# A change to a kernel

A Trainium2 kernel in raw Bass. Each change is traced through the code before it is run; then its result is given, and at the end why.

## The inputs

From the reference program:

~~~python
kernel_name = 'mk_prb_d1_jaxref_r8_3ebd5c'
~~~

The reference program's inputs, by name, type and shape:

~~~text
L0_attn_hidden_states: float32 [16, 512, 128]
L0_attn_Wq: float32 [128, 128]
L0_attn_bq: float32 [128]
L0_attn_Wk: float32 [128, 128]
L0_attn_bk: float32 [128]
L0_attn_Wv: float32 [128, 128]
L0_attn_bv: float32 [128]
L0_attn_Wo: float32 [128, 128]
L0_attn_bo: float32 [128]
L0_attn_rel_k: float32 [41, 8]
L0_attn_rel_v: float32 [41, 8]
L0_ffn_g1: float32 [128]
L0_ffn_g2: float32 [128]
L0_ffn_Wq: float32 [128, 128]
L0_ffn_Wkc: float32 [32, 128]
L0_ffn_Wvc: float32 [32, 128]
L0_ffn_Wo: float32 [128, 128]
L0_ffn_Wr: float32 [8, 128]
L0_ffn_expert_bias: float32 [8]
L0_ffn_sW1: float32 [128, 128]
L0_ffn_sW2: float32 [128, 128]
L0_ffn_sW3: float32 [128, 128]
L0_ffn_eW1: float32 [8, 128, 128]
L0_ffn_eW2: float32 [8, 128, 128]
L0_ffn_eW3: float32 [8, 128, 128]
~~~

## The kernel

This version passes the check below. Parts that the changes do not touch are left out, as marked.

~~~python
import math
from contextlib import ExitStack
import concourse.bass as bass
from concourse import mybir
F32 = mybir.dt.float32
BF16 = mybir.dt.bfloat16
ALU = mybir.AluOpType
ACT = mybir.ActivationFunctionType
AX = mybir.AxisListType
P = 128
B, S, E = 16, 512, 128
NT = S // P
H, HD = 16, 8
# ... lines 14 to 16 left out
FAR = 2 * MAX_REL
# ... lines 18 to 23 left out
G = H // 2
# ... lines 25 to 33 left out
NJ = 4
WARM = 20
V_COLS = 24 * (NJ - 1) + 32
PART_STORES = 16 * 3 * PARTS
UNITS = NT * H // NJ
PLACES = (0, 2, 1, 3)
def head_of(u, i):
    return u % 4 ^ i // 2
def spot(u, i):
    return (2 * (u % 2) + i) if i < 2 else (6 - 2 * (u % 2) + i - 2)
# ... lines 44 to 49 stand in the diff
JOBS += PREP
JOBS.sort(key=lambda job: job[0])
OF_ROW_BEFORE = [(0, "probs", j) for j in range(NJ)] + [(u, "features", n) for u in (0, 4) for n in range(2)]
OF_ROW_BEFORE += [(9, "out", n) for n in range(2)]
def of_row(b):
    def part(job):
        if job in PREP:
            return b + LEAD < B
        return b < B and (b > 0 or job not in OF_ROW_BEFORE) if b >= 0 and job not in OF_ROW_BEFORE else 0 < b <= B
    return [job for job in JOBS if part(job)]
# ... lines 60 to 70 stand in the diff
def attend(nc, w, scr):
    with ExitStack() as ctx:
        def sb(name, shape, dt=F32):
            return ctx.enter_context(nc.sbuf_tensor("a_" + name, shape, dt))
        def ps(name, banks=1):
            return ctx.enter_context(nc.psum_tensor("a_bank_" + name, [P, banks, 512], F32))
        def sem(name):
            return ctx.enter_context(nc.semaphore("a_s_" + name))
        ident = sb("ident", [P, P])
        wo = sb("wo", [P, E])
        v_bias = sb("v_bias", [P, NE, E])
        feat_w = sb("feat_w", [P, FC, P])
# ... lines 83 to 102 left out
        feat_t = sb("feat_t", [P, FC - 1, P])
        last_t = sb("last_t", [P, NT, P])
        inv_t, moved_t = sb("inv_t", [P, NT, P]), sb("moved_t", [P, NT, P])
        y_in = sb("y_in", [P, NT, E])
        o_sb = sb("o_sb", [P, NT, E])
        wq, wk, wv = (sb(n, [P, P]) for n in ("wq", "wk", "wv"))
        qk_bias, bias_q, left_less = sb("qk_bias", [P, 4]), sb("bias_q", [P, 1]), sb("left_less", [P, 1])
        relx = sb("relx", [P, H, FAR])
        bo = sb("bo", [P, E])
        X = sb("x", [P, NT, E])
        XNT = sb("xnt", [P, S])
        stats, mv, rstd, pows = sb("stats", [P, NT, 6]), sb("mv", [P, NT, 2]), sb("rstd", [P, NT]), sb("pows", [P, 2])
        T = [sb(f"t{n}", [P, S]) for n in range(3)]
        rest = [sb("rest0", [P, S]), T[1], T[2]]
        SP = [[sb(f"sp{n}{c}", [P, S], BF16) for c in range(PARTS)] for n in range(3)]
# ... lines 118 to 125 stand in the diff
        STACK = [(n, par, group) for n in range(3) for par in range(2) for group in range(PARTS)]
        SPREAD = [0, 0, 0, 2, 2, 2, 2, 2, 2, 1, 2, 2, 1, 0, 0, 0]
        QK_IN = 16 * len(STACK)
        left_in, win_left, win_band, win_ok = sem("left_in"), sem("win_left"), sem("win_band"), sem("win_ok")
        qk_in, win_in = [sem(f"qk_in{s}") for s in range(2)], sem("win_in")
# ... lines 131 to 138 stand in the diff
        far_ok, both_ok = sem("far_ok"), sem("both_ok")
        y_ld, y_ok, y_st = sem("y_ld"), sem("y_ok"), sem("y_st")
        pool = sem("pool")
        room, go = sem("room"), sem("go")
        prep_in, prep_ok, x_in = sem("prep_in"), sem("prep_ok"), sem("x_in")
        stats_ok, mv_ok, rstd_add, rstd_ok, x_less, xn_ok = (sem(n) for n in (
            "stats_ok", "mv_ok", "rstd_add", "rstd_ok", "x_less", "xn_ok"))
        hi_ok, rest_ok, mid_ok, lo_ok = ([sem(f"{n}{c}") for c in range(3)] for n in ("hi_ok", "rest_ok", "mid_ok", "lo_ok"))
        t2_ok = sem("t2_ok")
        out_xn, out_sp, out_qr, out_0 = sem("out_xn"), sem("out_sp"), sem("out_qr"), sem("out_0")
        bo_ok = sem("bo_ok")
        def need(eng, sm, b, per_row, c):
            value = b * per_row + c
            if not (isinstance(value, int) and value <= 0):
                eng.wait_ge(sm, value)
        def job_done(eng, b, job):
            need(eng, pt_ps, jobs_before(b, job), 1, 1)
        def bank_free(eng, b, job):
            need(eng, pt_ev[bank_of(job)], jobs_before(b, job, bank_of(job)), 1, 0)
        def job_read(eng, b, job):
            need(eng, pt_ev[bank_of(job)], jobs_before(b, job, bank_of(job)), 1, 1)
# ... lines 160 to 170 left out
        def _(sp):
# ... lines 172 to 176 left out
            sp.dma_start(ident[:], w["ident"]).then_inc(ident_in, 16)
# ... lines 178 to 180 left out
            for dst, src in ((wo[:], w["wo"]), (v_bias[:], w["v_edges"]),
                             (feat_w[:], w["feat_w"]), (keep[:], w["keep"]), (band[:], w["band"]),
                             (beyond[:], w["beyond"]),
                             (flat[:, 0:FC * P].rearrange("p (c e) -> p c e", e=P), w["feat_last"]),
# ... lines 185 to 208 left out
            def read_features(b, u):
# ... lines 210 to 220 left out
                if not (isinstance(b, int) and b == 0 and u == 5):
                    job_done(sp, b, (u - 1, "features", 1))
# ... lines 223 to 226 left out
            def prep(b, u):
# ... lines 228 to 237 left out
                if u == 12 and n + 1 < B:
                    job_done(sp, b, (3, "xt", 0))
                    sp.wait_ge(out_xn, 16 * n + 16)
                    load_x(n + 1)
                if u in (11, 12, 15):
                    store_qr(b, (11, 12, 15).index(u))
# ... lines 244 to 247 left out
            def store_qr(b, t):
                n, u = b + LEAD, (10, 11, 14, 15)[t]
                for hf in range(2):
                    job_read(sp, b, (u, "qr", hf))
# ... lines 252 to 260 left out
            def row(b, s, m, first=False, tail=False, lead=False):
                last = isinstance(b, int) and b == B - 1
                for u in range(12 if tail else UNITS):
# ... lines 264 to 275 left out
                    if not tail and not last and u == 3:
                        need(sp, s_ps, b, 2 * UNITS, 0)
# ... lines 278 to 281 left out
                    if not tail and not last:
                        done = sum(SPREAD[:u])
# ... lines 284 to 287 left out
                    if not first and u == 11:
                        sp.wait_ge(y_ok, b * 2 + 2)
# ... lines 290 to 296 left out
                    sp.wait_ge(exp_ok, b * 4 * UNITS + 4 * u + 4)
                    for i in (0, 2):
                        at = PROBS_AT[t % 2] + (i * H + head_of(u, i) * NJ) * QBLK * WIN
                        own = probs[u % 4][:, PLACES.index(i), t * P + i * QBLK:]
# ... lines 301 to 304 left out
            for sm, start in ((y_st, 16), (y_ok, 2)):
                sp.sem_inc(sm, start)
            for u in range(UNITS):
# ... lines 308 to 320 left out
            sp.dma_start(scr["qr"][B * NT, 0:1, 0:1], ident[0:1, 0:1]).then_inc(margin_out, 16)
# ... lines 322 to 327 left out
        def _(pe):
# ... lines 329 to 331 left out
            def prep(b, u):
# ... lines 333 to 335 left out
                for job in PREP:
                    if job[0] != u:
                        continue
                    bank = b_pt[bank_of(job)][:, 0]
                    bank_free(pe, b, job)
                    if job[1] == "xt":
                        pe.wait_ge(xn_ok, n + 1)
                        for t in range(NT):
                            ins = nc.tensor.transpose(bank[:, t * P:(t + 1) * P], X[:, t, :], ident[:])
                    elif job[1] in ("q", "k"):
                        job_read(pe, b, (3, "xt", 0))
                        ins = nc.tensor.matmul(bank, (wq if job[1] == "q" else wk)[:], XNT[:], start=True, stop=True)
                    elif job[1] == "v":
                        for t in range(NT):
                            ins = nc.tensor.matmul(bank[:, t * P:(t + 1) * P], XNT[:, t * P:(t + 1) * P], wv[:],
                                                   start=True, stop=True)
                    else:
                        job_read(pe, b, (5, "q", 0))
                        if job[2] == 0:
                            bank_free(pe, b, (u, "qr", 1))
                        t, hf = (10, 11, 14, 15).index(u), job[2]
                        rows_of = slice(hf * HALF, hf * HALF + HALF)
                        ins = nc.tensor.matmul(bank[:, 0:G * FAR], T[0][rows_of, t * P:(t + 1) * P],
                                               relx[rows_of, hf::2, :], start=True, stop=True)
                    ins.then_inc(pt_ps, 1)
            def scores(b, u, pair, s):
                need(pe, exp_ok, b, 4 * UNITS, 4 * (u - 1) + pair[1] + 1)
                pe.sem_inc(go, 1)
                for right in range(2):
                    for p in pair:
# ... lines 366 to 372 left out
                        for g in range(NJ):
                            half = (NJ * g + head_of(u, i)) // 2
                            ins = nc.tensor.matmul(b_s[g * QBLK:(g + 1) * QBLK, p, a:z],
                                                   Q[s][par:par + ROWS, half, at:at + QBLK],
                                                   keys[s][par:par + ROWS, half, a:z], start=a == 0, stop=z == S,
                                                   skip_group_check=True)
                ins.then_inc(s_ps, 1)
            def transpose(b, u, j):
                job = (u, "probs", j)
                bank_free(pe, b, job)
                pe.wait_ge(exp_ok, b * 4 * UNITS + 4 * (u - 1) + j + 1)
                for t in range(NT):
                    ins = nc.tensor.transpose(b_pt[bank_of(job)][:, 0, t * P:(t + 1) * P],
                                              probs[(u - 1) % 4][:, j, MAX_REL + t * P:MAX_REL + (t + 1) * P],
                                              ident[:])
                ins.then_inc(pt_ps, 1)
            def attended(b, u, s):
                t, hh = u // 4, u % 4
                after = (b, u + 2) if u < UNITS - 2 else (b + 1, 0)
                if u % 2 == 0:
                    for j in range(4):
# ... lines 394 to 400 stand in the diff
                    edge = EDGES.index(P if kt < t else 0)
                    for j in range(NJ):
                        out = b_o[32 * j:32 * j + 32, 0, t * P:(t + 1) * P].rearrange("p (a i q) -> p a i q", a=2, q=QBLK)
                        ins = nc.tensor.matmul(out, V[s][:, V_SLOTS.index((edge, kt)), j, hh * 24:hh * 24 + 32],
                                               blocks[:, :, :, kt * P + j * QBLK:kt * P + (j + 1) * QBLK],
                                               start=first, stop=False, skip_group_check=True)
                    first = False
                ins.then_inc(av_ps, 1)
            def features(b, u):
                job, nxt = (u, "features", 0), (u, "features", 1)
                flat = feat[:].rearrange("p h f -> p (h f)")
                pe.wait_ge(feat_ok, b * NT + u // 4 - 1)
                bank_free(pe, b, job)
                for c in range(FC - 1):
                    ins = nc.tensor.transpose(b_pt[bank_of(job)][:, 0, c * P:(c + 1) * P],
                                              flat[:, c * P:(c + 1) * P], ident[:])
                ins.then_inc(pt_ps, 1)
                bank_free(pe, b, nxt)
                ins = nc.tensor.transpose(b_pt[bank_of(nxt)][:, 0, 0:P], flat[:, (FC - 1) * P:], ident[:])
                ins.then_inc(pt_ps, 1)
            def weigh(b, u):
# ... lines 422 to 433 stand in the diff
                for n in range(2):
                    job = (9, "out", n)
                    bank_free(pe, b, job)
                    for t in (2 * n, 2 * n + 1):
                        ins = nc.tensor.matmul(b_pt[bank_of(job)][:, 0, (t % 2) * P:(t % 2 + 1) * P],
                                               o_sb[:, t, :], wo[:], start=True, stop=True)
                    ins.then_inc(pt_ps, 1)
            def row(b, s, m, first=False, tail=False, lead=False):
                if lead:
                    for u in range(UNITS):
                        prep(b, u)
                    pe.wait_ge(const_ok, N_CONST_OK)
                    return
                for u in range(10 if tail else UNITS):
                    if u == 0 and not tail:
                        pe.wait_ge(qk_in[s], m * QK_IN + QK_IN)
                    for pair in ((0, 1), (2, 3)):
                        if not tail:
                            scores(b, u, pair, s)
# ... lines 453 to 465 stand in the diff
                        features(b, u)
                    if u == 9 and not first:
                        project(b)
                    prep(b, u)
            for u in range(UNITS):
                prep(-LEAD, u)
            rows(pe, row)
        @block.vector
        def _(v):
# ... lines 475 to 483 left out
            def prep(b, u):
# ... lines 485 to 497 left out
                if u == 5:
                    job = (5, "q", 0)
                    job_done(v, b, job)
                    need(v, rest_ok[0], n, 1, 0)
                    v.wait_ge(prep_ok, 3)
                    nc.vector.tensor_scalar(T[0][:], b_pt[bank_of(job)][:, 0, :], Q_SCALE, bias_q[:], ALU.mult, ALU.add
                                            ).then_inc(pt_ev[bank_of(job)], 1)
# ... lines 505 to 514 left out
            nc.vector.tensor_tensor(v_bias[:], v_bias[:], v_in[:, 0:1, :].to_broadcast([P, NE, E]),
                                    ALU.add).then_inc(const_ok, 1)
            nc.vector.tensor_tensor(feat_w[:], feat_w[:], flat[:, 0:FC * P].rearrange("p (c e) -> p c e", e=P),
                                    ALU.subtract).then_inc(const_ok, 1)
            for u in range(UNITS):
                prep(-LEAD, u)
            def add_window(u, pair):
                t = u // 4
                first, last = t == 0 and pair == 0, t == NT - 1 and pair == 1
                for k, n in ((0, 1), (1, 1)) if first or last else ((0, 2),):
# ... lines 525 to 531 left out
                    ins = nc.vector.tensor_tensor(near, near, bass.AP(own.tensor, own.offset, [own.ap[0], [step, n], [1, z - a]]),
                                                  ALU.add)
                return ins
            def sum_moved(b, t, units):
                v.sem_inc(sum_ok, 1)
                for i in range(NQB):
                    a, z = (t * P - MAX_REL, t * P) if i == 0 else (t * P, t * P + i * QBLK - MAX_REL)
                    if a >= 0:
                        nc.vector.tensor_reduce(moved[:, t, i, units], all_probs[:, units, PLACES.index(i), MAX_REL + a:MAX_REL + z],
                                                AX.X, ALU.add)
            def read_probs(b, u, j):
                job = (u, "probs", j)
                job_done(v, b, job)
                need(v, av_ps, b, UNITS, (u - 1) // 2 * 2 - 2)
                nc.vector.tensor_copy(probs_t[(u - 1) // 2 % 2][:, spot(u - 1, PLACES[j]), :], b_pt[bank_of(job)][:, 0, :]
                                      ).then_inc(pt_ev[bank_of(job)], 1)
            def row(b, s, m, first=False, tail=False, lead=False):
                if lead:
                    for u in range(UNITS):
                        prep(b, u)
                    return
                for u in range(10 if tail else UNITS):
                    for pair in range(2):
                        if not tail:
                            v.wait_ge(s_ps, b * 2 * UNITS + 2 * u + pair + 1)
# ... lines 557 to 560 left out
                            need(v, exp_ok, b, 4 * UNITS, 4 * (u - 1) + 2 * pair + 2)
                            v.wait_ge(add_ok, b * 2 * UNITS + 2 * u + pair + 1)
# ... lines 563 to 566 left out
                    if u % 4 == 1 and not (first if u == 1 else tail):
                        t = (u // 4 - 1) % NT
                        need(v, exp_ok, b, 4 * UNITS, 4 * (u - 1))
                        sum_moved(b, t, slice(2, 4))
                        need(v, wide_ok, b, 2 * NT, 2 * (u // 4 - 1))
                        nc.vector.reciprocal(inv[:], sums[:, t].rearrange("p i h -> p (i h)")).then_inc(inv_ok, 1)
                    if u % 4 == 3 and not tail:
                        need(v, exp_ok, b, 4 * UNITS, 4 * (u - 1))
                        need(v, wide_ok, b, 2 * NT, 2 * (u // 4 + 1 - NT))
                        sum_moved(b, u // 4, slice(0, 2))
                    if u % 4 == 0 and not (first if u < 8 else tail):
                        job = (u, "features", 1)
                        t = (u // 4 - 2) % NT
                        job_done(v, b, job)
                        if t == 0:
                            need(v, w_ps, b, NT, 0)
                            need(v, att_ok, b, 1, 0)
                        nc.vector.tensor_copy(last_t[:, t], b_pt[bank_of(job)][:, 0, 0:P]).then_inc(pt_ev[bank_of(job)], 1)
# ... lines 585 to 595 stand in the diff
                        v.wait_ge(bo_ok, b)
                        nc.vector.tensor_tensor(y_in[:, 2:4, :], y_in[:, 2:4, :],
                                                b_pt[bank_of(job)][:, 0, 0:2 * P].rearrange("p (t e) -> p t e", e=E),
                                                ALU.add).then_inc(pt_ev[bank_of(job)], 1)
                        job_read(v, b, job)
                        v.sem_inc(y_ok, 1)
                    prep(b, u)
            rows(v, row)
        @block.scalar
        def _(act):
            act.wait_ge(prep_in, 16 * 5)
            act.wait_ge(prep_ok, 3)
            def read_qr(b, u, t):
                n = b + LEAD
                for hf in range(2):
                    job = (u, "qr", hf)
                    bank = b_pt[bank_of(job)][:, 0, 0:G * FAR].rearrange("p (h r) -> p h r", r=FAR)
                    job_done(act, b, job)
                    need(act, out_qr, n, 16 * NT, 16 * 2 * (t // 2))
                    need(act, out_0, n, 16 * NQB, 0)
                    nc.scalar.activation(QR0[:, t, hf::2], bank[:, :, 0], ACT.Copy)
                    nc.scalar.activation(QR[t % 2][:, hf::2, :], bank, ACT.Copy).then_inc(pt_ev[bank_of(job)], 1)
            def high(n, k):
                need(act, out_sp, n, PART_STORES, 0)
                nc.scalar.activation(SP[k][0][:], T[k][:], ACT.Copy).then_inc(hi_ok[k], 1)
            def middle(n, k):
                act.wait_ge(rest_ok[k], n + 1)
                nc.scalar.activation(SP[k][1][:], rest[k][:], ACT.Copy).then_inc(mid_ok[k], 1)
            def prep(b, u):
# ... lines 625 to 627 left out
                if u == 3:
                    job = (3, "xt", 0)
                    job_done(act, b, job)
                    nc.scalar.activation(XNT[:], b_pt[bank_of(job)][:, 0, :], ACT.Copy).then_inc(pt_ev[bank_of(job)], 1)
                if u == 6:
                    job = (6, "k", 0)
                    job_done(act, b, job)
                    need(act, lo_ok[1], n, 1, 0)
                    nc.scalar.activation(T[1][:], b_pt[bank_of(job)][:, 0, :], ACT.Identity, bias=qk_bias[:, 1:2]
                                         ).then_inc(pt_ev[bank_of(job)], 1)
                    job_read(act, b, (5, "q", 0))
                    high(n, 0)
                if u == 7:
                    job_read(act, b, (6, "k", 0))
# ... lines 642 to 647 left out
                if u in (10, 11, 14, 15):
                    read_qr(b, u, (10, 11, 14, 15).index(u))
                if u in (12, 13, 14):
                    middle(n, u - 12)
                if u == 13:
                    job = (13, "v", 0)
                    job_done(act, b, job)
# ... lines 655 to 657 left out
                    nc.scalar.activation(v_in[:], b_pt[bank_of(job)][:, 0, :].rearrange("p (t e) -> p t e", e=E), ACT.Copy
                                         ).then_inc(pt_ev[bank_of(job)], 1)
            for u in range(UNITS):
                prep(-LEAD, u)
            def read_probs(b, u, j):
                job = (u, "probs", j)
                job_done(act, b, job)
                need(act, av_ps, b, UNITS, (u - 1) // 2 * 2 - 2)
                nc.scalar.activation(probs_t[(u - 1) // 2 % 2][:, spot(u - 1, PLACES[j]), :], b_pt[bank_of(job)][:, 0, :], ACT.Copy
                                     ).then_inc(pt_ev[bank_of(job)], 1)
            def row(b, s, m, first=False, tail=False, lead=False):
                if lead:
                    for u in range(UNITS):
# ... lines 671 to 674 left out
                for u in range(10 if tail else UNITS):
                    t = u // 4
                    for pair in range(2):
# ... lines 678 to 681 left out
                        act.wait_ge(max_ok, b * 2 * UNITS + 2 * u + pair + 1)
                        need(act, p_out[u % 4], b, 32 * NT, 32 * t)
                        if u % 4 == 0:
                            need(act, inv_ok, b, NT, t + 1 - NT)
                        for j in (2 * pair, 2 * pair + 1):
                            if u > 3 or u == 3 and not first:
                                job_done(act, b, (u - 3, "probs", j))
                            elif not first:
                                job_done(act, b - 1, (u + UNITS - 3, "probs", j))
# ... lines 691 to 701 stand in the diff
                        need(act, w_ps, b, NT, u // 4 - 2)
                        nc.scalar.activation(feat_t[:], b_pt[bank_of(job)][:, 0, :].rearrange("p (c q) -> p c q", q=P),
                                             ACT.Copy).then_inc(pt_ev[bank_of(job)], 1)
                    if u == 9 and not first:
                        job = (9, "out", 0)
                        job_done(act, b, job)
                        act.wait_ge(att_ok, b)
                        nc.scalar.activation(o_sb[:, 0:2, :], b_pt[bank_of(job)][:, 0, 0:2 * P]
                                             .rearrange("p (t e) -> p t e", e=E), ACT.Copy
                                             ).then_inc(pt_ev[bank_of(job)], 1)
                    prep(b, u)
            rows(act, row)
        @block.gpsimd
        def _(g):
# ... lines 716 to 718 left out
            def prep(b, step):
# ... lines 720 to 722 left out
                if step == 0:
                    g.wait_ge(mv_ok, n + 1)
                    nc.gpsimd.tensor_tensor(rstd[:], mv[:, :, 1], pows[:, 0:1].to_broadcast([P, NT]), ALU.add
# ... lines 726 to 748 left out
            def make_v(b, kt, s):
                if kt == 0:
                    job_read(g, b - LEAD, (13, "v", 0))
                    need(g, av_ps, b, UNITS, -UNITS)
                for e in range(NE):
                    if (e, kt) not in V_SLOTS:
                        continue
                    one = V[s][:, V_SLOTS.index((e, kt))]
                    part, (sj, nj) = one.ap[0], one.ap[1]
                    out = bass.AP(one.tensor, one.offset, [part, [sj, nj], [32, NJ], [1, HD]])
                    ins = nc.gpsimd.tensor_tensor(out, v_in[:, kt, :].rearrange("p (j h d) -> p j h d", j=NJ, d=HD),
                                                  v_bias[:, e, :].rearrange("p (j h d) -> p j h d", j=NJ, d=HD), ALU.add)
                if kt == NT - 1:
                    ins.then_inc(v_ok, 1)
            def make_feature(b, t):
# ... lines 764 to 766 left out
                if t == 3:
                    job_done(g, b + 1, (0, "features", 1))
                elif not (isinstance(b, int) and b == 0 and t == 0):
                    job_done(g, b, (4 * t + 4, "features", 1))
                nc.gpsimd.tensor_tensor(inv_wide[:], inv[:].rearrange("p (h o) -> p h o", o=1).to_broadcast([P, H, HD]),
                                        ones[:], ALU.mult).then_inc(wide_ok, 1)
                for i, units, heads in ((0, slice(0, 4), slice(0, 4)), (2, slice(0, 4, 2), slice(1, 4, 2)),
                                        (2, slice(1, 4, 2), slice(0, 4, 2))):
# ... lines 775 to 784 left out
                for k in range(4):
                    g.wait_ge(pool, at + k + 1)
                    nc.gpsimd.tensor_tensor(left[:, :, 0:n], left[:, :, 0:n], left[:, :, n:2 * n], ALU.add).then_inc(pool, 1)
# ... lines 788 to 790 left out
                nc.gpsimd.tensor_tensor(feat[:, :, 0:1], left[:, :, 0:1], left[:, :, 1:2], ALU.add).then_inc(feat_ok, 1)
            def make_window(b, t, s):
# ... lines 793 to 798 left out
                need(g, max_ok, b, 2 * UNITS, 8 * (t - 1))
# ... lines 800 to 808 left out
                nc.gpsimd.tensor_tensor(own[:, :, 0:places], own[:, :, 0:places], left_win, ALU.add).then_inc(win_ok, 1)
            def row(b, s, m, first=False, tail=False, lead=False):
# ... lines 811 to 819 left out
                if tail:
# ... lines 821 to 823 left out
                    nc.gpsimd.tensor_tensor(y_in[:], y_in[:], bo[:].rearrange("p (o e) -> p o e", o=1)
                                            .to_broadcast([P, NT, E]), ALU.add).then_inc(bo_ok, 1)
                    add_out(b)
                    return
                for t in range(NT):
                    if t < NT - 1:
                        make_window(b, t + 1, s)
                    elif not last:
# ... lines 832 to 836 left out
                    if t == 1 and not first:
                        g.wait_ge(y_ld, b * 16)
                        nc.gpsimd.tensor_tensor(y_in[:], y_in[:], bo[:].rearrange("p (o e) -> p o e", o=1)
                                                .to_broadcast([P, NT, E]), ALU.add).then_inc(bo_ok, 1)
                    if t or not first:
                        make_feature(b - 1 if t == 0 else b, (t - 1) % NT)
                    if not last and t < 2:
                        for kt in (2 * t, 2 * t + 1):
                            make_v(b + 1, kt, 1 - s)
                    if t == 2 and not first:
                        add_out(b)
# ... lines 848 to 854 stand in the diff
                nc.gpsimd.tensor_tensor(o_sb[:], o_sb[:], inv_t[:], ALU.mult).then_inc(att_ok, 1)
            def add_out(b):
                job_read(g, b, (9, "out", 0))
                g.wait_ge(bo_ok, b)
                nc.gpsimd.tensor_tensor(y_in[:, 0:2, :], y_in[:, 0:2, :], o_sb[:, 0:2, :], ALU.add).then_inc(y_ok, 1)
            rows(g, row)
H2, D2 = 4, 32
MIX_JOBS = [(u, "probs", j) for u in range(NT) for j in range(H2)]
MIX_OLD = [(0, "probs", j) for j in range(H2)] + [(1, "inv", 0), (3, "out", 0)]
MIX_NEW = [(1, "nx", 0), (2, "q", 0), (2, "k", 0), (3, "v", 0)]
# ... lines 865 to 867 left out
def mix_jobs_before(b, job, bank=None):
    def count(jobs):
        return sum(bank is None or MIX_JOBS.index(x) % 2 == bank for x in jobs)
# ... lines 871 to 873 left out
    earlier = MIX_JOBS[:MIX_JOBS.index(job)]
    if isinstance(b, int):
        return sum(count(of_row(n)) for n in range(-1, b)) + count([x for x in earlier if x in of_row(b)])
    return b * count(MIX_JOBS) + count(of_row(-1)) - count(MIX_OLD) + count(earlier)
def mix(nc, w, scr):
    with ExitStack() as ctx:
        def sb(name, shape, dt=F32):
            return ctx.enter_context(nc.sbuf_tensor("m_" + name, shape, dt))
        def ps(name, banks=1):
            return ctx.enter_context(nc.psum_tensor("m_bank_" + name, [P, banks, 512], F32))
        def sem(name):
            return ctx.enter_context(nc.semaphore("m_s_" + name))
        ident, wq, wk, wo = (sb(n, [P, P]) for n in ("ident", "wq", "wk", "wo"))
# ... lines 887 to 907 left out
        b_s = ps("s", H2)
        b_pt = [ps(f"pt{n}") for n in range(2)]
        b_o = [ps(f"o{s}") for s in range(2)]
        const_in, const_ok = sem("const_in"), sem("const_ok")
        N_IN = 16 * 6
        xn_in, sq_ok, ms_ok, rms_ok, nx_ok = sem("xn_in"), sem("sq_ok"), sem("ms_ok"), sem("rms_ok"), sem("nx_ok")
        s_ps, max_ok, exp_ok = sem("s_ps"), sem("max_ok"), sem("exp_ok")
        pt_ps, pt_ev = sem("pt_ps"), [sem("pt_ev0"), sem("pt_ev1")]
        av_ps, inv_ok, wide_ok, att_ok = sem("av_ps"), sem("inv_ok"), sem("wide_ok"), sem("att_ok")
        xo_in, xo_out = sem("xo_in"), sem("xo_out")
        def need(eng, sm, b, per_row, c):
            value = b * per_row + c
            if not (isinstance(value, int) and value <= 0):
                eng.wait_ge(sm, value)
        def bank_of(job):
            return MIX_JOBS.index(job) % 2
        def job_done(eng, b, job):
            need(eng, pt_ps, mix_jobs_before(b, job), 1, 1)
        def bank_free(eng, b, job):
            need(eng, pt_ev[bank_of(job)], mix_jobs_before(b, job, bank_of(job)), 1, 0)
        def job_read(eng, b, job):
            need(eng, pt_ev[bank_of(job)], mix_jobs_before(b, job, bank_of(job)), 1, 1)
# ... lines 930 to 941 left out
        def _(sp):
            for dst, src in ((ident[:], w["ident"]), (wq[:], w["m_wq"]), (wk[:], w["m_wk"]), (wo[:], w["m_wo"]),
# ... lines 944 to 947 left out
            def row(b, s, kind):
                own, old, new = parts(kind)
# ... lines 950 to 952 left out
                if old:
                    need(sp, xo_out, b, 16, 0)
                    sp.dma_start(xo[:], scr["xn"][b - 1]).then_inc(xo_in, 16)
                    job_read(sp, b, (3, "out", 0))
# ... lines 957 to 960 left out
        def _(pe):
            pe.wait_ge(const_in, N_IN)
            def small(b, s, u, what):
                job = (u, what, 0)
                bank = b_pt[bank_of(job)]
                bank_free(pe, b, job)
                if what == "inv":
                    pe.wait_ge(wide_ok, b + 1)
                    for t in range(NT):
                        ins = nc.tensor.transpose(bank[:, 0, t * P:(t + 1) * P],
                                                  inv_wide[:, t].rearrange("p h d -> p (h d)"), ident[:])
                elif what == "nx":
                    need(pe, nx_ok, b, 1, 2)
                    for t in range(NT):
                        ins = nc.tensor.transpose(bank[:, 0, t * P:(t + 1) * P], nx[:, t, :], ident[:])
                elif what in ("q", "k"):
                    job_read(pe, b, (1, "nx", 0))
                    ins = nc.tensor.matmul(bank[:, 0, :], (wq if what == "q" else wk)[:], nx_t[:], start=True, stop=True)
                elif what == "v":
                    for t in range(NT):
                        ins = nc.tensor.matmul(bank[:, 0, t * D2:(t + 1) * D2], nx_t[:, t * P:(t + 1) * P], wv[:],
                                               start=True, stop=True)
                else:
                    pe.wait_ge(att_ok, b + 1)
                    for t in range(NT):
                        ins = nc.tensor.matmul(bank[:, 0, t * P:(t + 1) * P], att_t[:, t, :], wo[:], start=True, stop=True)
                ins.then_inc(pt_ps, 1)
            def attended(b, u, s):
                after = (b, u + 1) if u < NT - 1 else (b + 1, 0)
                for j in (2, 3):
                    job_read(pe, after[0], (after[1], "probs", j))
                if u == 0:
                    need(pe, att_ok, b, 1, 0)
                for kt in range(NT):
                    for h in range(H2):
                        ins = nc.tensor.matmul(b_o[s][32 * h:32 * h + 32, 0, u * P:(u + 1) * P], V[s][:, kt, :],
                                               probs_t[u % 2][:, h, kt * P:(kt + 1) * P],
                                               start=kt == 0, stop=kt == NT - 1, skip_group_check=True)
                ins.then_inc(av_ps, 1)
            def row(b, s, kind):
                own, old, new = parts(kind)
                for u in range(NT):
                    if u == 0 and own:
                        for job in ((2, "q", 0), (2, "k", 0), (3, "v", 0)):
                            job_read(pe, b - 1, job)
                    for pair in ((0, 1), (2, 3)):
# ... lines 1007 to 1012 left out
                        if (own and u) or (old and not u):
                            for j in pair:
                                job = (u, "probs", j)
                                bank_free(pe, b, job)
                                pe.wait_ge(exp_ok, b * 4 * NT + 4 * (u - 1) + j + 1)
                                for t in range(NT):
                                    ins = nc.tensor.transpose(b_pt[bank_of(job)][:, 0, t * P:(t + 1) * P],
                                                              probs[:, j, t * P:(t + 1) * P], ident[:])
                                ins.then_inc(pt_ps, 1)
                    if u > 1 and own:
                        attended(b, u - 2, s)
                    elif u < 2 and old:
                        attended(b - 1, u + NT - 2, 1 - s)
                    for what, at, wanted in (("inv", 1, old), ("nx", 1, new), ("q", 2, new), ("k", 2, new),
                                             ("v", 3, new), ("out", 3, old)):
# ... lines 1028 to 1031 left out
        def _(v):
# ... lines 1033 to 1035 left out
            def row(b, s, kind):
                own, old, new = parts(kind)
                for u in range(NT):
                    for pair in range(2):
# ... lines 1040 to 1044 left out
                        if (own and u) or (old and not u):
                            job = (u, "probs", 2 * pair + 1)
                            job_done(v, b, job)
                            need(v, av_ps, b, NT, u - 2)
                            nc.vector.tensor_copy(probs_t[(u - 1) % 2][:, 2 * pair + 1, :], b_pt[bank_of(job)][:, 0, :]
                                                  ).then_inc(pt_ev[bank_of(job)], 1)
                        if u == 1 and pair == 0 and new:
# ... lines 1052 to 1054 left out
                            nc.vector.tensor_scalar(rms[:], mean_sq[:], 1.0 / E, RMS_EPS, ALU.mult, ALU.add
                                                    ).then_inc(ms_ok, 1)
                    if u == 0 and old:
# ... lines 1058 to 1060 left out
                    if u == 1 and new:
                        need(v, rms_ok, b, 1, 2)
                        if kind != "lead":
                            job_done(v, b - 1, (1, "nx", 0))
# ... lines 1065 to 1067 left out
                    if u == 1 and new:
                        job = (1, "nx", 0)
                        job_done(v, b, job)
                        if kind != "lead":
                            job_done(v, b - 1, (3, "v", 0))
                        nc.vector.tensor_scalar(nx_t[:], b_pt[bank_of(job)][:, 0, :], g1[:], None, ALU.mult
                                                ).then_inc(pt_ev[bank_of(job)], 1)
                    if u == 2 and old:
                        job_read(v, b, (1, "inv", 0))
                        v.wait_ge(av_ps, b * NT)
                        if not (isinstance(b, int) and b == 1):
                            job_done(v, b - 1, (3, "out", 0))
                        nc.vector.tensor_tensor(att_t[:].rearrange("p t q -> p (t q)"), b_o[1 - s][:, 0, :], inv_t[:], ALU.mult
                                                ).then_inc(att_ok, 1)
                    if u == 2 and new:
                        job = (2, "k", 0)
                        job_done(v, b, job)
                        need(v, s_ps, b, 2 * NT, 0)
                        nc.vector.tensor_copy(K[1 - s][:], b_pt[bank_of(job)][:, 0, :]).then_inc(pt_ev[bank_of(job)], 1)
                    if u == 3 and old:
                        job = (3, "out", 0)
                        job_done(v, b, job)
                        v.wait_ge(xo_in, b * 16)
                        nc.vector.tensor_tensor(xo[:], xo[:], b_pt[bank_of(job)][:, 0, :]
                                                .rearrange("p (t e) -> p t e", e=E), ALU.add
                                                ).then_inc(pt_ev[bank_of(job)], 1)
            rows(v, row)
        @block.gpsimd
        def _(g):
            g.wait_ge(const_ok, 2)
            def row(b, s, kind):
                own, old, new = parts(kind)
# ... lines 1100 to 1102 left out
                if old:
                    g.wait_ge(inv_ok, b + 1)
                    if not (isinstance(b, int) and b == 1):
                        job_done(g, b - 1, (1, "inv", 0))
# ... lines 1107 to 1112 left out
        def _(act):
            act.wait_ge(const_in, N_IN)
            def row(b, s, kind):
                own, old, new = parts(kind)
                for u in range(NT):
                    for pair in range(2):
                        if (own and u) or (old and not u):
# ... lines 1120 to 1122 left out
                            nc.scalar.activation(probs_t[(u - 1) % 2][:, 2 * pair, :], b_pt[bank_of(job)][:, 0, :],
                                                 ACT.Copy).then_inc(pt_ev[bank_of(job)], 1)
# ... lines 1125 to 1141 left out
                    if u == 1 and old:
# ... lines 1143 to 1145 left out
                        nc.scalar.activation(inv_t[:], b_pt[bank_of(job)][:, 0, :], ACT.Copy
                                             ).then_inc(pt_ev[bank_of(job)], 1)
                    if u == 2 and new:
# ... lines 1149 to 1151 left out
                        nc.scalar.activation(Q[1 - s][:], b_pt[bank_of(job)][:, 0, :], ACT.Copy, scale=D2 ** -0.5
                                             ).then_inc(pt_ev[bank_of(job)], 1)
                    if u == 3 and new:
# ... lines 1155 to 1157 left out
                        nc.scalar.activation(V[1 - s][:], b_pt[bank_of(job)][:, 0, 0:NT * D2]
                                             .rearrange("p (t d) -> p t d", d=D2), ACT.Copy
                                             ).then_inc(pt_ev[bank_of(job)], 1)
# ... lines 1161 to 1165 left out
def experts(nc, w, scr, out):
    with ExitStack() as ctx:
        def sb(name, shape, dt=F32):
            return ctx.enter_context(nc.sbuf_tensor("e_" + name, shape, dt))
        def ps(name):
            return ctx.enter_context(nc.psum_tensor("e_bank_" + name, [P, 512], F32))
        def sem(name):
            return ctx.enter_context(nc.semaphore("e_s_" + name))
        ident = sb("ident", [P, P])
# ... lines 1175 to 1193 left out
        const_in, const_ok = sem("const_in"), sem("const_ok")
        N_IN = 16 * 5
        weights_in = sem("weights_in")
        x_in, y_in, stored = sem("x_in"), sem("y_in"), sem("stored")
        sq_ok, ms_ok, rms_ok, nx_ok = sem("sq_ok"), sem("ms_ok"), sem("rms_ok"), sem("nx_ok")
        t_ps, t_ev, r_ps, r_ev, exp_in, exp_ok, comb_ok = (sem(n) for n in (
            "t_ps", "t_ev", "r_ps", "r_ev", "exp_in", "exp_ok", "comb_ok"))
        g_ps, u_ps, y_ps, gate_ok, hid_ok, y_ev, base_ok = (sem(n) for n in (
            "g_ps", "u_ps", "y_ps", "gate_ok", "hid_ok", "y_ev", "base_ok"))
        w_ok = sem("w_ok")
        routed = sem("routed")
        CHAIN = 18
        def need(eng, sm, b, per_row, c):
            value = b * per_row + c
            if not (isinstance(value, int) and value <= 0):
                eng.wait_ge(sm, value)
# ... lines 1210 to 1287 left out
        def _(act):
            act.wait_ge(const_in, N_IN)
            def row(b, s, kind):
                for n in range(NEXP):
# ... lines 1292 to 1298 left out
                    if n == 3 and kind != "last":
# ... lines 1300 to 1302 left out
                        nc.scalar.activation(nx_t[1 - s][:], b_t[:], ACT.Copy, scale=g2[:]).then_inc(t_ev, 1)
# ... lines 1304 to 1309 left out
        def _(v):
# ... lines 1311 to 1313 left out
            def add(b, s, n):
                k = buf(s, n)
                v.wait_ge(y_ps, b * NEXP + n + 1)
                if n == 0:
                    v.wait_ge(base_ok, b + 1)
                    nc.vector.tensor_tensor(y[s][:].rearrange("p t e -> p (t e)"), y[s][:].rearrange("p t e -> p (t e)"),
                                            b_y[k][:], ALU.add).then_inc(y_ev, 1)
# ... lines 1321 to 1347 left out
            def logits(b):
                need(v, r_ps, b, 1, 2)
                need(v, comb_ok, b, 1, 1)
                nc.vector.tensor_tensor(probs[:], b_r[:, 0:NT * NX].rearrange("p (t e) -> p t e", e=NX),
                                        r_bias[:].rearrange("p (o e) -> p o e", o=1).to_broadcast([P, NT, NX]),
                                        ALU.add).then_inc(r_ev, 1)
# ... lines 1354 to 1357 left out
            def first_pick(b):
                need(v, exp_ok, b, 2, 3)
                nc.vector.tensor_reduce(total[:], probs[:], AX.X, ALU.add).then_inc(routed, 1)
# ... lines 1361 to 1365 left out
            def second_pick(b):
                one_of(b, 6, one0)
                chain(b, 9)
                nc.vector.scalar_tensor_tensor(rest[:], one0[:], TAKEN, probs[:], ALU.mult, ALU.add).then_inc(routed, 1)
# ... lines 1370 to 1373 left out
            def weights(b, s):
                need(v, exp_ok, b, 2, 4)
                nc.vector.tensor_scalar(w_0[:], w_1[:], 1.0, None, ALU.add).then_inc(routed, 1)
# ... lines 1377 to 1385 left out
                nc.vector.tensor_tensor(comb[1 - s][:], one0[:], one1[:], ALU.add).then_inc(comb_ok, 1)
            def row(b, s, kind):
                for n in range(NEXP):
# ... lines 1389 to 1399 left out
                    if n == 0:
                        need(v, sq_ok, b, NT, 2 * NT)
                        need(v, nx_ok, b, 1, 1)
                        nc.vector.tensor_scalar(rms[:], mean_sq[:], 1.0 / E, RMS_EPS, ALU.mult, ALU.add).then_inc(ms_ok, 1)
# ... lines 1404 to 1421 left out
        def _(g):
            g.wait_ge(const_ok, 2)
            def row(b, s, kind):
# ... lines 1425 to 1430 left out
                nc.gpsimd.tensor_tensor(y[1 - s][:], y[1 - s][:], x1[1 - s][:], ALU.add).then_inc(base_ok, 1)
# ... lines 1432 to 1437 left out
def program(nc, a, out):
    scr = {
# ... lines 1440 to 1443 left out
        "parts": nc.dram_tensor("scr_parts", (B, 3, PARTS, P, S), BF16, kind="Internal").ap(),
# ... lines 1445 to 1451 left out
def lay_out(inputs):
# ... lines 1453 to 1463 left out
    feat_w, feat_last = np.zeros((P, FC, P), f), np.zeros((P, FC, P), f)
# ... lines 1465 to 1471 left out
    first = {n: np.concatenate([g["L0_ffn_e" + n], g["L0_ffn_s" + n][None]]).transpose(2, 0, 1)
             for n in ("W1", "W2", "W3")}
# ... lines 1474 to 1499 left out
~~~

## The check

Each version is built for the chip and then run in the instruction-level simulator with its race detector on. The run must end, and the outputs must be finite and agree with the reference within bounds. A version can fail by a data race, a semaphore race, a deadlock, NaN or inf, wrong values, a read of memory that it has not written, or a refusal by the build. The simulator fills memory that was never written with NaN and refuses most reads of bytes that still belong to an earlier tile.

## Change 1, to the kernel above

~~~diff
--- before.py
+++ after.py
@@ -44,6 +44,7 @@
 FC = H * NF // P
 V_SLOTS = [(e, kt) for kt in range(NT) for e in range(NE) if not (kt == NT - 1 and EDGES[e])]
 LEAD = 2
+PT_BANKS = 3
 JOBS = [(u, "probs", j) for u in range(UNITS) for j in range(NJ)]
 JOBS += [(u, "features", n) for u in range(0, UNITS, 4) for n in range(2)] + [(9, "out", n) for n in range(2)]
 PREP = [(3, "xt", 0), (5, "q", 0), (6, "k", 0), (13, "v", 0)] + [(u, "qr", n) for u in (10, 11, 14, 15) for n in range(2)]
@@ -60,11 +61,11 @@
 OF_ROW = {b: of_row(b) for b in range(-LEAD, B + 1)}
 def jobs_before(b, job, bank=None):
     def count(jobs):
-        return sum(bank is None or JOBS.index(x) % 2 == bank for x in jobs)
+        return sum(bank is None or bank_of(x) == bank for x in jobs)
     earlier = JOBS[:JOBS.index(job)]
     return sum(count(OF_ROW[n]) for n in range(-LEAD, b)) + count([x for x in earlier if x in OF_ROW[b]])
 def bank_of(job):
-    return JOBS.index(job) % 2
+    return JOBS.index(job) % PT_BANKS
 def warm_up(nc, bank, ident, count):
     for _ in range(count):
         nc.tensor.matmul(bank, ident, ident, start=True, stop=True)
@@ -118,8 +119,8 @@
         QR = [sb(f"qr{k}", [P, H, FAR]) for k in range(2)]
         QR0 = sb("qr_first", [P, NT, H])
         b_s = ps("s", NJ)
-        b_pt = [ps(f"pt{n}") for n in range(2)]
-        b_o, b_w = ps("o"), ps("w")
+        b_pt = [ps(f"pt{n}") for n in range(PT_BANKS)]
+        b_o = ps("o")
         const_in, const_ok, margin_out = sem("const_in"), sem("const_ok"), sem("margin_out")
         N_CONST_IN, N_CONST_OK = 16 * 9, 8
         ident_in = sem("ident_in")
@@ -131,8 +132,8 @@
         add_ok, seen = sem("add_ok"), sem("seen")
         v_in_ok, v_ok = sem("v_in_ok"), sem("v_ok")
         s_ps, max_ok, exp_ok = sem("s_ps"), sem("max_ok"), sem("exp_ok")
-        pt_ps, pt_ev = sem("pt_ps"), [sem("pt_ev0"), sem("pt_ev1")]
-        av_ps, w_ps, o_ev, w_ev = sem("av_ps"), sem("w_ps"), sem("o_ev"), sem("w_ev")
+        pt_ps, pt_ev = sem("pt_ps"), [sem(f"pt_ev{n}") for n in range(PT_BANKS)]
+        av_ps, w_ps, o_ev = sem("av_ps"), sem("w_ps"), sem("o_ev")
         p_out = [sem(f"p_out{k}") for k in range(4)]
         f_in, l_in, feat_ok = sem("f_in"), sem("l_in"), sem("feat_ok")
         inv_ok, wide_ok, spread_ok, sum_ok, att_ok = (sem(n) for n in ("inv_ok", "wide_ok", "spread_ok", "sum_ok", "att_ok"))
@@ -394,7 +395,9 @@
                         job_read(pe, after[0], (after[1], "probs", j))
                 if u == 0:
                     pe.wait_ge(v_ok, b + 1)
-                    need(pe, o_ev, b, 1, 0)
+                    need(pe, o_ev, b, 2, -1)
+                if u == UNITS // 2:
+                    need(pe, o_ev, b, 2, 0)
                 first = hh == 0
                 blocks = probs_t[u // 2 % 2][:].rearrange("p (a i) k -> p a i k", a=2)[:, :, 2 * (u % 2):2 * (u % 2) + 2]
                 for kt in range(NT):
@@ -422,12 +425,10 @@
                 t = (u // 4 - 2) % NT
                 for n in range(2):
                     job_read(pe, b, (u - 1, "features", n))
-                if t == 0:
-                    need(pe, w_ev, b, 1, 0)
                 for c in range(FC):
-                    ins = nc.tensor.matmul(b_w[:, 0, t * P:(t + 1) * P], feat_w[:, c, :],
+                    ins = nc.tensor.matmul(b_o[:, 0, t * P:(t + 1) * P], feat_w[:, c, :],
                                            feat_t[:, c, :] if c < FC - 1 else last_t[:, t, :],
-                                           start=c == 0, stop=c == FC - 1)
+                                           start=False, stop=c == FC - 1, skip_group_check=True)
                 ins.then_inc(w_ps, 1)
             def project(b):
                 pe.wait_ge(att_ok, b)
@@ -453,13 +454,13 @@
                         if pair[0]:
                             if u > 2 and not tail:
                                 attended(b, u - 3, s)
-                                if first and u == 3:
-                                    warm_up(nc, b_w[:, 0, 0:P], ident[:], WARM)
                             elif u < 3 and not first:
                                 attended(b - 1, u + UNITS - 3, 1 - s)
                         for j in pair:
                             if (u and not tail) or (u == 0 and not first):
                                 transpose(b, u, j)
+                    if first and u == 2:
+                        warm_up(nc, b_o[:, 0, 0:P], ident[:], WARM)
                     if u % 4 == 1 and not (first if u < 8 else tail):
                         weigh(b, u)
                     if u % 4 == 0 and not (first if u < 8 else tail):
@@ -585,11 +586,6 @@
                         v.wait_ge(wide_ok, b * 2 * NT + 2 * (u // 4 - 1))
                         nc.vector.transpose(inv_t[:, t], inv_wide[:].rearrange("p h d -> p (h d)"))
                         nc.vector.transpose(moved_t[:, t], moved_wide[:].rearrange("p h d -> p (h d)")).then_inc(spread_ok, 1)
-                    if u == 6 and not first:
-                        v.wait_ge(w_ps, b * NT)
-                        v.wait_ge(o_ev, b)
-                        nc.vector.tensor_tensor(o_sb[:], o_sb[:], b_w[:, 0, :].rearrange("p (t q) -> p t q", q=P),
-                                                ALU.add).then_inc(w_ev, 1)
                     if u == 9 and not first:
                         job = (9, "out", 1)
                         job_done(v, b, job)
@@ -691,11 +687,13 @@
                             nc.scalar.activation(probs[u % 4][:, j, MAX_REL:MAX_REL + S], b_s[:, j, :], ACT.Exp,
                                                  bias=neg_max[:, j:j + 1], accum_out=sums[:, t, PLACES[j], head_of(u, PLACES[j]):head_of(u, PLACES[j]) + 1]
                                                  ).then_inc(exp_ok, 1)
-                    if u == 2 and not first:
-                        act.wait_ge(av_ps, b * UNITS)
-                        need(act, y_ok, b, 2, 0)
-                        nc.scalar.activation(o_sb[:], b_o[:, 0, :].rearrange("p (t q) -> p t q", q=P), ACT.Copy
-                                             ).then_inc(o_ev, 1)
+                    if u == 6 and not first or u == UNITS - 1:
+                        old = u == 6
+                        tiles = slice(2 * old, 2 * old + 2)
+                        need(act, w_ps, b, NT, 0 if old else 2)
+                        need(act, y_ok, b, 2, 0 if old else 2)
+                        nc.scalar.activation(o_sb[:, tiles, :], b_o[:, 0, :].rearrange("p (t q) -> p t q", q=P)[:, tiles, :],
+                                             ACT.Copy).then_inc(o_ev, 1)
                     if u % 4 == 0 and not (first if u < 8 else tail):
                         job = (u, "features", 0)
                         job_done(act, b, job)
@@ -848,7 +846,7 @@
                     if t > 1:
                         prep(b, t)
             def scale(b):
-                g.wait_ge(w_ev, b)
+                g.wait_ge(o_ev, 2 * b)
                 g.wait_ge(spread_ok, b * NT)
                 nc.gpsimd.tensor_tensor(o_sb[:], o_sb[:], moved_t[:], ALU.add).then_inc(both_ok, 1)
                 g.wait_ge(both_ok, b)
~~~

### Trace

1. Hunks in order.
 - `PT_BANKS = 3`; `bank_of` becomes `JOBS.index(job) % PT_BANKS`, and `jobs_before` counts through it.
 - `b_pt` grows to three banks; `b_w` goes, `b_o` stays.
 - `pt_ev` becomes three semaphores; `w_ev` goes.
 - `attended`: unit 0 waits for `o_ev` at 2b-1, unit 8 for 2b.
 - `weigh` writes `b_o` with `start=False`; its `w_ev` wait goes.
 - The warm-up moves to u == 2 and writes `b_o`.
 - VectorE loses its add of `b_w` into `o_sb`.
 - ScalarE copies `b_o` in halves: tiles 2:4 at u == 6, tiles 0:2 at u == 15.
 - GpSimd `scale` waits for `o_ev` at 2b.

2. PSUM space. `b_s` takes 4 banks, `b_pt` 3, `b_o` 1: 8 of 8. Before it was 4 + 2 + 1 + 1 = 8. It fits.

3. Job banks. `JOBS` has 64 + 8 + 2 + 4 + 8 = 86 entries. 86 is not a multiple of 3, but `bank_of` uses the index within one row, so a job keeps its bank in every row. `jobs_before` sums the actual lists `OF_ROW[n]` per bank, so the counts follow. Could two jobs of one bank be in flight, letting increments from ScalarE and VectorE mix? PE issues `bank_free(pe, b, job)` before each job, which requires all earlier reads of that bank. The increments on one `pt_ev` therefore stay serial. Closed.

4. Waits that might have leaned on two banks. `attended` on even units does `job_read` for all four `probs` jobs, whose consecutive indices cover all three banks. Each count is cumulative, so earlier copies into `probs_t` are covered. `weigh` waits for both `features` jobs by name. The q and k projections wait for `xt` by name, and the qr jobs for `q`. ScalarE guards `feat_t` by `w_ps`. Closed.

5. `w_ps` counts. Row 0 weighs at u = 9 and 13, giving 2. Row b weighs at u = 1, 5, 9, 13. After u = 5 of row b the total is 2 + 4(b-1) + 2 = 4b, the value wanted at u = 6. After u = 13 it is 4b + 2, the value wanted at u = 15. Both match.

6. `o_ev` counts. Row 0 makes one increment, at u = 15. Row b reaches 2b at u = 6 and 2b + 1 at u = 15. Unit 0 of row b runs on PE at u = 3 and wants 2b - 1, which the previous row's u = 15 supplied. Unit 8 runs at u = 11 and wants 2b, supplied at u = 6. `scale` wants 2b, so both halves of row b-1 are in `o_sb`. No cycle: the u = 6 copy needs the weigh at u = 5 and `y_ok` at 2b, and PE does not wait for it before u = 11.

7. `o_sb` reuse. SP starts `y_ok` at 2 and each row after row 0 adds two. At u = 15 of row b the wait is 2b + 2, which includes GpSimd's and VectorE's use of this row's output. VectorE's increment follows the `out` job 1, so PE has finished reading `o_sb`. At u = 6 the wait is 2b, reached by the end of row b-1. Closed.

8. Shared bank, access overlap. At u = 6 ScalarE reads `b_o` tiles 2:4 after `w_ps` reaches 4b. PE then goes on to `attended(b, 3)`, writing tile 0 of the same bank; unit 3 has no `o_ev` wait. The bytes differ, but bank and quadrants are the same. At u = 15 the read of tiles 0:2 likewise has no order against unit 12, which writes tile 3. The Trainium skill's PSUM page says two engines on one bank and quadrant at once collide even at disjoint columns. Before the change, `o_ev` kept unit 0 out until the whole bank had been read, and `b_w` was separate. Whether the check reports it depends on whether its detector works on banks or on bytes, and perhaps on actual overlap; so this stands as a possible fault.

9. Accumulation onto `attended`. `weigh` now must add to what attention left in the tile's columns, with the written bits deciding. `attended` has `first = hh == 0` and `start=first`, over j = 0..3 at partitions 32j. So units 0, 4, 8 and 12 each issue a start in all four quadrants. The PSUM page says such a matmul clears the bits of its entire 2 KiB bank on the quadrants written, not merely its own columns. `b_o` is one bank of 512 fp32, holding all four tiles.

10. First trip, row 0. PE runs unit u-3 at step u. Units 0..3 run at u = 3..6 and fill columns 0:128 with bits set. Unit 4 (t = 1, hh = 0) runs at u = 7 with start, clearing the bits of columns 0:128 as well as the rest. Units 5 and 6 at u = 8 and 9 write only columns 128:256. Then `weigh` at u = 9 has t = (2-2) % 4 = 0 and issues c = 0 on columns 0:128 with `start=False`. The bits are clear, so it overwrites the attention sum, and later c values add to the feature part alone. Is there a start-free path around this? The order of `attended` before `weigh` is PE program order, so none.

11. Middle trips. Tile 1 comes from units 4..7 at u = 7..10; unit 8 starts at u = 11; `weigh` for t = 1 comes at u = 13. It overwrites too. Tile 2: units 8..11 at u = 11..14, unit 12 starts at u = 15, weigh at u = 1 of the next row. It overwrites. Tile 3: units 12..15 end at u = 2, unit 0 of the next row starts at u = 3, weigh at u = 5. It overwrites.

12. Last row. In the tail, `attended` runs only for u < 3, so no unit 0 start comes before the weigh at u = 5; tile 3 of the last row alone accumulates properly. Every other tile loses the probability-times-V contribution and keeps only the feature term.

13. Does `skip_group_check=True` alter this? It is a checking argument on the matmul; the bit behaviour follows the flag, and the simulator follows written bits. Formerly nothing accumulated over a foreign start: within one t the four units ran consecutively, and `weigh` had its own bank with `start=c == 0`. This fault is not closed.

14. Warm-up at u == 2 of the first row writes `b_o` columns 0:128 before unit 0 at u = 3, on the same PE queue. Unit 0 restarts them. Harmless.

15. Weighing. The cleared bits occur on every schedule and drop the attention sum from nearly all tiles, leaving finite but wrong values. The unordered same-bank reads of step 8 would be reported earlier if the detector treats banks as units, which remains uncertain. The forecast is wrong values, with a data race as the second possibility.

Verdict before the run: it gives wrong values (chance of passing: 9 in 100).

### Result

The version failed with a data race.

~~~text
PsumBankConflict: PSUM bank conflict (core 0): PE WRITE(a_bank_o) and the earlier Activation READ(a_bank_o) both use PSUM bank 7, partitions 0-31, and nothing orders them: the earlier instruction is Activation instruction #221 and engine PE is only synchronized with Activation instructions through #220.
Prior Instruction I-31679 : ACT Activation wait:S[a_s_y_ok]>=2 out=[dt.float32@a_o_sb_set+256:[[512, 128], [1, 256]]] in=[dt.float32@a_bank_o_set+256:[[512, 128], [1, 256]], 0, 1, 0] func=ActivationFunctionType.Copy  update:S[a_s_o_ev]++1
Current Instruction I-5522 :  PE Matmult wait:S[a_s_pt_ev0]>=44 out=[dt.float32@a_bank_o_set+128:[[512, 32], [1, 128]]] in=[dt.float32@a_probs_t0_set:[[4096, 128], [2048, 2], [512, 2], [1, 32]], dt.float32@a_v1_set:[[2912, 128], [1, 32]]] start_tensor_calc=True stop_tensor_calc=False tile_size=(128, 32) tile_position=(0, 0) 
~~~

## Trying a fix

Step 8 found it: row 1's ScalarE copy #221 reads `a_bank_o` from +256; TensorE is ordered through #220 only when writing +128. A repair needs exclusive bank turns both ways, plus zeroed columns in place of the starts faulted in steps 9 to 11.

~~~diff
--- before.py
+++ after.py
@@ -396,8 +396,9 @@
                 if u == 0:
                     pe.wait_ge(v_ok, b + 1)
-                    need(pe, o_ev, b, 2, -1)
-                if u == UNITS // 2:
-                    need(pe, o_ev, b, 2, 0)
-                first = hh == 0
+                if u == 4:
+                    need(pe, o_ev, b, 4, 0)
+                if u == 13:
+                    need(pe, o_ev, b, 4, 2)
+                first = isinstance(b, int) and b == 0 and u == 0
                 blocks = probs_t[u // 2 % 2][:].rearrange("p (a i) k -> p a i k", a=2)[:, :, 2 * (u % 2):2 * (u % 2) + 2]
                 for kt in range(NT):
@@ -692,7 +693,11 @@
                         tiles = slice(2 * old, 2 * old + 2)
                         need(act, w_ps, b, NT, 0 if old else 2)
+                        if not tail:
+                            act.wait_ge(av_ps, b * UNITS + u - 2)
                         need(act, y_ok, b, 2, 0 if old else 2)
-                        nc.scalar.activation(o_sb[:, tiles, :], b_o[:, 0, :].rearrange("p (t q) -> p t q", q=P)[:, tiles, :],
-                                             ACT.Copy).then_inc(o_ev, 1)
+                        done = b_o[:, 0, :].rearrange("p (t q) -> p t q", q=P)[:, tiles, :]
+                        nc.scalar.activation(o_sb[:, tiles, :], done, ACT.Copy).then_inc(o_ev, 1)
+                        need(act, o_ev, b, 4, -1 if old else 1)
+                        nc.scalar.activation(done, done, ACT.Copy, scale=0.0).then_inc(o_ev, 1)
                     if u % 4 == 0 and not (first if u < 8 else tail):
                         job = (u, "features", 0)
@@ -847,5 +852,5 @@
                         prep(b, t)
             def scale(b):
-                g.wait_ge(o_ev, 2 * b)
+                g.wait_ge(o_ev, 4 * b)
                 g.wait_ge(spread_ok, b * NT)
                 nc.gpsimd.tensor_tensor(o_sb[:], o_sb[:], moved_t[:], ALU.add).then_inc(both_ok, 1)
~~~

Copies wait for units 3 and 12, the last bank writes of steps 6 and 15; units 4 and 13 wait for copy and clearing. `o_ev` reaches 4b, then 4b + 2. Only row 0's unit 0 starts; every later sum meets clear bits or zeros, so `weigh` adds. No wait looks circular, since TensorE issues step 6's transposes before waiting. Left-out dependencies that leaned on two job banks or the old whole-bank copy remain the main risk. Chance of passing: 79 in 100.

The patched version passed the check.

The pass shows race-free, correct values in the simulator; the patched version was not run on a chip. The patch cures the fault. No run tested the `start` or zeroing hunks alone. It orders the copies after units 3 and 12 and before units 4 and 13, and adds a clearing pass, whose zeros nothing uses in the tail. "Only row 0's unit 0 starts" is false: `warm_up` also writes `b_o` with `start=True`. The `isinstance(b, int)` test leans on the left-out `rows`.

## Why change 1 failed

The rule is the PSUM page's: two engines on one bank and quadrant collide even at disjoint columns. Before the change the u == 2 copy waited for `av_ps` at b * UNITS, unit 0 waited `need(pe, o_ev, b, 1, 0)`, and `weigh` wrote `b_w`, so no `b_o` matmul fell between copy and wait. By the page's measurements a chip would be harmed whenever the accesses overlap: error 1004 and wrong reads.

The trace in hindsight. Step 8 found the right fault but named the wrong partner, and step 15 ranked it second because the detector might work on bytes. The message names the bank and the partitions, and its two accesses share no column, so the detector works by bank. The printed check does not say this; the PSUM page's rule is by bank and quadrant, which was reason to rank the collision higher.

Step 8 named unit 3 at u = 6 and unit 12 at u = 15; the message names unit 4. In the failing version units 3 and 12 are each likely ordered before the copy of their step through ScalarE's probability reads, whose call is not printed; the patched version states that order with its `av_ps` wait.

After the u == 15 copy the next write is unit 13. In the rows whose list still has the `PREP` jobs (`b + LEAD < B`) it is held: the qr reads are indices 84 and 85, banks 0 and 1, and `transpose(b, u, j)` for j = 0 and 1 frees those banks first. Rows 14 and 15 have no qr reads, and no printed wait of the failing version orders unit 13 after the copy there; that run stopped before them. The patched version adds the wait at unit 13 in every row. The same index arithmetic at u = 7 would have shown the gap at unit 4.

Step 6's remark that PE does not wait for the u == 6 copy before u = 11 holds for `o_ev` alone: `scores` at u = 8 needs unit 7's exponentials, which ScalarE issues after that copy. Its finding of no cycle stands.

The bit-clearing fault of steps 9 to 12 follows from the PSUM page, but no run shows it: the failing run stopped at the race. The patched version lacks it. After the warm-up, one unit in the whole run starts in `b_o`, once in each quadrant, and the columns are zeroed after each copy, which is the one seed that the page calls safe whether a bit is set or clear.

To carry over. When a copy out of one PSUM bank is split or moved into a period where TensorE writes other columns of that bank, look for an order between the copy and the matmuls on both sides of it that write the same bank and quadrants, the last one before it and the next one after it, since the collision rule is by bank and quadrant rather than by column.
